# A change to a kernel

A Trainium2 kernel in raw Bass. Each change is traced through the code before it is run; then its result is given, and at the end why.

## The inputs

From the reference program:

~~~python
kernel_name = 'mk_dlrm_tower_d1_rec_r8_2b502e'
~~~

The reference program's inputs, by name, type and shape:

~~~text
r_dense_features: float32 [512, 128]
ids: int32 [512, 26]
tbl_0: float32 [12500, 128]
tbl_1: float32 [12500, 128]
tbl_2: float32 [1000, 128]
tbl_3: float32 [125000, 128]
tbl_4: float32 [1250, 128]
tbl_5: float32 [12500, 128]
tbl_6: float32 [1250, 128]
tbl_7: float32 [12500, 128]
tbl_8: float32 [1250, 128]
tbl_9: float32 [12500, 128]
tbl_10: float32 [1000, 128]
tbl_11: float32 [12500, 128]
tbl_12: float32 [1000, 128]
tbl_13: float32 [1000, 128]
tbl_14: float32 [1250, 128]
tbl_15: float32 [1000, 128]
tbl_16: float32 [1000, 128]
tbl_17: float32 [12500, 128]
tbl_18: float32 [1250, 128]
tbl_19: float32 [12500, 128]
tbl_20: float32 [1250, 128]
tbl_21: float32 [1250, 128]
tbl_22: float32 [1250, 128]
tbl_23: float32 [1250, 128]
tbl_24: float32 [1000, 128]
tbl_25: float32 [1000, 128]
W_top1: float32 [607, 512]
b_top1: float32 [512]
W_top2: float32 [512, 256]
b_top2: float32 [256]
W_top3: float32 [256, 1]
~~~

## The kernel

This version passes the check below.

~~~python
from contextlib import ExitStack
import numpy as np
import concourse.bass as bass
from concourse import mybir
F32 = mybir.dt.float32
F32R = mybir.dt.float32r
I16 = mybir.dt.int16
I32 = mybir.dt.int32
ALU = mybir.AluOpType
ACT = mybir.ActivationFunctionType
P = 128
BATCH = 512
D = 128
TABLES = 26
SLOTS = TABLES + 1
SLOT_PITCH = 32
HID1, HID2 = 512, 256
TILES = BATCH // P
EARLY, LATE = 6, 6
RESIDENT = EARLY + LATE
GATHERED = TABLES - RESIDENT
COLUMNS = LATE + GATHERED
FIRST_SLOT = 1 + EARLY
FIRST_GROUPS = [(0, 4), (4, 4), (8, 4), (12, 4), (16, 4)]
LATER_GROUPS = [(6, 4), (10, 4), (14, 3), (17, 2), (19, 1)]
NG = 5
T_BANKS = 3
PAIRS = [(r, r + 1) for r in range(0, RESIDENT, 2)]
EARLY_PAIRS = EARLY // 2
RAW_PAIRS = 3
SPLIT_PAIRS = 2
MASKS = 6
AHEAD = 3
QUADS = 4
MATMULS = P // QUADS
HALF = (SLOTS - 1) // 2
ROW_PITCH = 40
K_ROWS = 9
K_PAIRS = K_ROWS * HALF
K_TILES = SLOTS // K_ROWS
EARLY_GROUPS = {0: [0], 1: [1, 2]}
WITHIN_GROUP, WITHIN_STEP = 3, 4
MASKS_AHEAD = 3
WARM_UP, WARM_KEEP = 4, 8
KNOWN_ON_DVE = 6
B1, B2, W3, ROW_ID = 0, HID1 // P, HID1 // P + HID2 // P, HID1 // P + 2 * (HID2 // P)
W1D, W1P, W2, W_END = 0, 2 * HID1, (2 + K_TILES) * HID1, (2 + K_TILES) * HID1 + (HID1 // P) * HID2
def build(nc, dense_t, ids, early_ids, late_ids, early, late, gathered, weights, columns, out):
    n_rows = [a.shape[1] // (2 * D) for a in early for _ in range(2)] + [t.shape[0] // P for t in late]
    assert all(n_rows[a] == n_rows[b] for a, b in PAIRS)
    kinds = sorted(set(n_rows))
    row_id = {n: ROW_ID + sum(kinds[:i]) for i, n in enumerate(kinds)}
    most = max(n_rows)
    first_step = [sum(n_rows[a] for a, _ in PAIRS[:b]) for b in range(len(PAIRS) + 1)]
    single = n_rows[0]
    assert AHEAD <= single and 2 * MASKS > single
    def masks_to(step):
        return step + min(step, single)
    with ExitStack() as ctx:
        def sb(name, shape, dt=F32):
            return ctx.enter_context(nc.sbuf_tensor(name, shape, dt))
        def sem(name):
            return ctx.enter_context(nc.semaphore(name))
        ids_sb = sb("ids_sb", [P, ids.shape[1]], I32)
        emb = sb("emb", [P, COLUMNS + GATHERED, D])
        ident = sb("ident", [P, P])
        table = sb("table", [P, RAW_PAIRS, 2 * most * D])
        high = sb("high", [P, SPLIT_PAIRS, 2 * most * D], F32R)
        low = sb("low", [P, SPLIT_PAIRS, 2 * most * D], F32R)
        ids_h = sb("ids_h", [P, RESIDENT, BATCH], I16)
        id_rows = sb("id_rows", [EARLY, BATCH], I16)
        id_exact = sb("id_exact", [EARLY, BATCH], F32R)
        row_of = sb("row_of", [EARLY, EARLY, P], F32R)
        mask = sb("mask", [P, MASKS, 2, BATCH], F32R)
        known = sb("known", [D, 1 + RESIDENT, BATCH])
        xT = sb("xT", [D, MATMULS, QUADS, SLOT_PITCH])
        inter_s = sb("inter_s", [P, SLOTS * (ROW_PITCH + 1) + 1])
        pairs_s = sb("pairs_s", [P, K_TILES, K_PAIRS])
        pairs = sb("pairs", [P, K_TILES, P])
        w_sb = sb("w_sb", [P, W_END])
        w1_sum = sb("w1_sum", [P, HID1])
        col_sb = sb("col_sb", [P, columns.shape[1]])
        h1 = sb("h1", [P, HID1 // P, P])
        h2 = sb("h2", [P, HID2 // P, P])
        table_load = sb("table_load", [1, 2])
        y_row = sb("y_row", [1, BATCH])
        prod = ctx.enter_context(nc.psum_tensor("prod", [P, MATMULS, SLOT_PITCH], F32))
        half_bank = [prod[:, h * MATMULS // 2:(h + 1) * MATMULS // 2, :].rearrange("p j g -> p (j g)")
                     for h in range(2)]
        bank = [ctx.enter_context(nc.psum_tensor(f"bank{i}", [P, 512], F32)) for i in range(6)]
        l1_bank = [bank[0], bank[1]]
        pt_bank = [bank[2], half_bank[0], half_bank[1]]
        y_bank = bank[2]
        t_bank = [bank[3], bank[4], bank[5]]
        l2_bank = half_bank
        id_bank = t_bank + [y_bank] + l1_bank
        look_banks = [half_bank, l1_bank, half_bank] * 2
        s_ids = sem("s_ids")
        s_early_ids = sem("s_early_ids")
        s_late_ids = sem("s_late_ids")
        s_id_exact = sem("s_id_exact")
        s_row_of = sem("s_row_of")
        s_spread = sem("s_spread")
        s_ids_h = sem("s_ids_h")
        s_table = [sem(f"s_table{i}") for i in range(1 + len(PAIRS))]
        s_dense = sem("s_dense")
        s_w = sem("s_w")
        s_col = sem("s_col")
        s_gather_first = [sem(f"s_gather_first{g}") for g in range(NG)]
        s_gather = [[sem(f"s_gather{i}_{g}") for g in range(NG)] for i in range(2)]
        s_first = sem("s_first")
        s_zero = sem("s_zero")
        s_ident = sem("s_ident")
        s_w1sum = sem("s_w1sum")
        s_mask = sem("s_mask")
        s_used = sem("s_used")
        s_high = sem("s_high")
        s_low = sem("s_low")
        s_known = sem("s_known")
        s_ready_act = sem("s_ready_act")
        s_tr = sem("s_tr")
        s_pack = [sem(f"s_pack{g}") for g in range(NG)]
        s_prod = sem("s_prod")
        s_blk = sem("s_blk")
        s_wrap = sem("s_wrap")
        s_pick = [sem(f"s_pick{k}") for k in range(K_TILES)]
        s_ptr = sem("s_ptr")
        s_pair = [sem(f"s_pair{k}") for k in range(K_TILES)]
        s_l1 = sem("s_l1")
        s_h1_act = sem("s_h1_act")
        s_h1_dve = sem("s_h1_dve")
        s_l2 = sem("s_l2")
        s_h2_act = sem("s_h2_act")
        s_h2_dve = sem("s_h2_dve")
        s_l3 = sem("s_l3")
        s_y = sem("s_y")
        s_out = sem("s_out")
        blocks = inter_s[:, 0:SLOTS * ROW_PITCH].rearrange("s (g f) -> s g f", f=ROW_PITCH)
        def part_of(part, slots, r):
            n = n_rows[r] * D
            return part[:, r // 2 % slots, r % 2 * n:(r % 2 + 1) * n]
        def raw(r):
            return part_of(table, RAW_PAIRS, r)
        def split(part, r):
            return part_of(part, SPLIT_PAIRS, r)
        def samples(b):
            return slice(0 if b < EARLY_PAIRS else P, BATCH)
        def looked(r):
            n = BATCH - samples(r // 2).start
            return look_banks[r // 2][r % 2][:, 0:n]
        def made(step, b):
            return mask[:, step % MASKS, :, samples(b)]
        def made_single(r, k):
            i = r * single + k
            return mask[:, i // 2 % MASKS, i % 2, :]
        def partners(k):
            first = (ROW_PITCH + 1) * K_ROWS * k + 1
            rows = inter_s[:, first:first + K_ROWS * (ROW_PITCH + 1)]
            return rows.rearrange("s (g f) -> s g f", g=K_ROWS)[:, :, 0:HALF]
        def picked(k):
            return pairs_s[:, k, :].rearrange("s (g f) -> s g f", g=K_ROWS)
        def slots(first, n):
            return xT[:, :, :, first:first + n].rearrange("d j q f -> d q j f")
        def group_bank(g):
            return t_bank[g % T_BANKS]
        def groups(t):
            return LATER_GROUPS if t else FIRST_GROUPS
        def pack(t, g):
            first, n = groups(t)[g]
            return (slots(FIRST_SLOT + first, n),
                    group_bank(g)[:, 0:n * P].rearrange("d (f q j) -> d q j f", f=n, q=QUADS))
        def pack_known(t, first, n):
            return (slots(first, n), known[:, first:first + n, t * P:(t + 1) * P].rearrange(
                "d f (q j) -> d q j f", q=QUADS))
        def pack_looked(r):
            return (slots(1 + r, 1), looked(r)[:, 0:P].rearrange("d (f q j) -> d q j f", f=1, q=QUADS))
        def keep_looked(r):
            return known[:, 1 + r, samples(r // 2)], looked(r)
        def rows(t, c):
            return emb[:, c if t % 2 == 0 else COLUMNS - LATE + c, :]
        def w1_pairs(k):
            return w_sb[0:K_PAIRS, W1P + k * HID1:W1P + (k + 1) * HID1]
        block = ctx.enter_context(nc.Block())
        @block.sync
        def _(sp):
            sp.dma_start(ids_sb[:], ids).then_inc(s_ids, 16)
            n = single * D
            for r in range(2):
                sp.dma_start(raw(r), early[0][:, r * n:(r + 1) * n]).then_inc(s_table[r], 16)
            for b in range(1, EARLY_PAIRS):
                sp.dma_start(table[:, b, 0:2 * n_rows[2 * b] * D], early[b]).then_inc(s_table[1 + b], 16)
            sp.dma_start(known[:, 0, :], dense_t).then_inc(s_dense, 16)
            sp.dma_start(w_sb[:], weights).then_inc(s_w, 16)
            sp.dma_start(ids_h[:, EARLY:, :], late_ids.partition_broadcast(P)).then_inc(s_late_ids, 16)
            for r in range(EARLY, RESIDENT):
                sp.wait_ge(s_low, 2 * (r // 2 - RAW_PAIRS) + 2)
                sp.dma_start(raw(r), late[r - EARLY].rearrange("(p k) d -> p (k d)", p=P)
                             ).then_inc(s_table[1 + r // 2], 16)
            sp.wait_ge(s_y, 1 + TILES)
            sp.dma_start(out.rearrange("b o -> o b"), y_row[:]).then_inc(s_out, 16)
            sp.wait_ge(s_out, 16)
        @block.gpsimd
        def _(pool):
            nc.gpsimd.memset(ident[:], 0.0).then_inc(s_zero, 1)
            pool.wait_ge(s_zero, 1)
            nc.gpsimd.affine_select(out=ident[:], in_=ident[:], compare_op=ALU.not_equal, fill=1.0, base=0,
                                    pattern=[[-1, P]], channel_multiplier=1).then_inc(s_ident, 1)
            pool.wait_ge(s_ids, 16)
            for t in range(TILES):
                column = COLUMNS + (t - 1) * GATHERED - LATE if t else 0
                for g, (first, n) in enumerate(groups(t)):
                    if t >= 2:
                        turned = [h for h, (c, m) in enumerate(groups(t - 2)) if c < first + n]
                        pool.wait_ge(s_tr, NG * (t - 2) + turned[-1] + 1)
                    for c in range(first, first + n):
                        nc.gpsimd.indirect_dma_start(
                            out=rows(t, c), out_offset=None, in_=gathered[c],
                            in_offset=bass.IndirectOffsetOnAxis(ap=ids_sb[:, column + c:column + c + 1], axis=0),
                        ).then_inc(s_gather[t % 2][g] if t else s_gather_first[g], 16)
        @block.tensor
        def _(pe):
            def look_up_first():
                for r in range(2):
                    pe.wait_ge(s_high, r + 1)
                    for k in range(single):
                        pe.wait_ge(s_mask, r * single + k + 1)
                        nc.tensor.matmul(looked(r), split(high, r)[:, k * D:(k + 1) * D], made_single(r, k),
                                         start=(k == 0), stop=False)
                        if k == AHEAD - 1:
                            pe.wait_ge(s_low, r + 1)
                        for i in range(0 if k == AHEAD - 1 else k, k + 1) if k >= AHEAD - 1 else ():
                            nc.tensor.matmul(looked(r), split(low, r)[:, i * D:(i + 1) * D], made_single(r, i),
                                             start=False, stop=(i == single - 1)).then_inc(s_used, 1)
            def look_up(b, within=None):
                n = n_rows[2 * b]
                for k in range(n):
                    step = first_step[b] + k
                    pe.wait_ge(s_mask, masks_to(step + 1))
                    if k == 0:
                        pe.wait_ge(s_high, 2 * b + 2)
                    for r in PAIRS[b]:
                        for part in (high, low):
                            if k == 0 and part is low:
                                pe.wait_ge(s_low, r + 1)
                            mm = nc.tensor.matmul(looked(r), split(part, r)[:, k * D:(k + 1) * D],
                                                  made(step, b)[:, r % 2, :],
                                                  start=(k == 0 and part is high),
                                                  stop=(k == n - 1 and part is low))
                    mm.then_inc(s_used, 1)
                    if within and k == WITHIN_STEP:
                        within()
            def turn(t, g):
                first, n = groups(t)[g]
                for i in range(n):
                    mm = nc.tensor.transpose(group_bank(g)[:, i * P:(i + 1) * P], rows(t, first + i), ident[:])
                mm.then_inc(s_tr, 1)
            def turn_first(g):
                if g >= T_BANKS:
                    pe.wait_ge(s_pack[g - T_BANKS], 1)
                pe.wait_ge(s_gather_first[g], 16 * FIRST_GROUPS[g][1])
                turn(0, g)
            def turn_next(p, some):
                def bank_free(g):
                    if g >= T_BANKS:
                        pe.wait_ge(s_pack[g - T_BANKS], p + 1)
                with nc.tensor.If(p == 2):
                    for g in some:
                        bank_free(g)
                        pe.wait_ge(s_gather[0][g], 16 * LATER_GROUPS[g][1])
                        turn(2, g)
                with nc.tensor.Else():
                    with nc.tensor.If(p < TILES):
                        for g in some:
                            bank_free(g)
                            pe.wait_ge(s_gather[1][g], (p + 1) * (8 * LATER_GROUPS[g][1]))
                            turn(1, g)
            def layer1(n, weights, x, last):
                return nc.tensor.matmul(l1_bank[n // 2][:, (n % 2) * P:(n % 2 + 1) * P],
                                        weights[:, n * P:(n + 1) * P], x,
                                        start=(weights is w1_sum and n % 2 == 0), stop=last,
                                        skip_group_check=True)
            def dense_part(samples):
                for n in range(HID1 // P):
                    layer1(n, w1_sum, known[:, 0, samples], False)
            def keep_busy(n):
                for _ in range(n):
                    nc.tensor.matmul(half_bank[1][:, 0:P], ident[:], ident[:], start=True, stop=True)
            pe.wait_ge(s_ident, 1)
            keep_busy(WARM_UP)
            pe.wait_ge(s_row_of, 1)
            pe.wait_ge(s_id_exact, 1)
            for r in range(EARLY):
                nc.tensor.matmul(id_bank[r][:], row_of[:, r, :], id_exact[:], start=True, stop=True
                                 ).then_inc(s_spread, 1)
            keep_busy(WARM_KEEP)
            look_up_first()
            pe.wait_ge(s_ids_h, EARLY)
            for g in EARLY_GROUPS[0]:
                turn_first(g)
            look_up(1)
            for g in EARLY_GROUPS[1]:
                turn_first(g)
            pe.wait_ge(s_known, 2)
            look_up(2, within=lambda: turn_first(WITHIN_GROUP))
            pe.wait_ge(s_known, 4)
            pe.wait_ge(s_w1sum, 1)
            dense_part(slice(0, P))
            turn_first(NG - 1)
            with nc.tensor.Fori(1, TILES + 1) as p:
                pe.wait_ge(s_ready_act, p)
                pe.wait_ge(s_pack[NG - 1], p)
                for i in range(MATMULS):
                    for q in range(QUADS):
                        x = xT[:, i, q, 0:SLOTS]
                        mm = nc.tensor.matmul(prod[SLOT_PITCH * q:SLOT_PITCH * q + SLOTS, i, 0:SLOTS], x, x,
                                              start=True, stop=True)
                mm.then_inc(s_prod, 1)
                for k in range(K_TILES):
                    pe.wait_ge(s_pick[k], p)
                    if k == 0:
                        pe.wait_ge(s_y, p)
                    nc.tensor.transpose(pt_bank[k][0:K_PAIRS, 0:P], pairs_s[:, k, :],
                                        ident[:]).then_inc(s_ptr, 1)
                    if k == 0:
                        turn_next(p, (0, 1))
                pe.wait_ge(s_pair[0], p)
                for n in range(HID1 // P):
                    layer1(n, w1_pairs(0), pairs[0:K_PAIRS, 0, :], False)
                for n in range(HID1 // P):
                    for k in range(1, K_TILES):
                        if n == 0:
                            pe.wait_ge(s_pair[k], p)
                        mm = layer1(n, w1_pairs(k), pairs[0:K_PAIRS, k, :], k == K_TILES - 1)
                    if n % 2:
                        mm.then_inc(s_l1, 1)
                turn_next(p, (2, 3))
                for half in range(2):
                    pe.wait_ge((s_h1_act, s_h1_dve)[half], p)
                    for m in range(HID2 // P):
                        for c in (2 * half, 2 * half + 1):
                            first = W2 + c * HID2 + m * P
                            mm = nc.tensor.matmul(l2_bank[m][:, 0:P], w_sb[:, first:first + P], h1[:, c, :],
                                                  start=(c == 0), stop=(c == HID1 // P - 1))
                        if half == 1:
                            mm.then_inc(s_l2, 1)
                for m in range(HID2 // P):
                    pe.wait_ge((s_h2_act, s_h2_dve)[m], p)
                    mm = nc.tensor.matmul(y_bank[0:1, 0:P], col_sb[:, W3 + m:W3 + m + 1],
                                          h2[:, m, :], start=(m == 0), stop=(m == HID2 // P - 1))
                mm.then_inc(s_l3, 1)
                with nc.tensor.If(p == 1):
                    for b in range(EARLY_PAIRS, len(PAIRS)):
                        if b == EARLY_PAIRS + 2:
                            pe.wait_ge(s_known, 6)
                        look_up(b)
                    pe.wait_ge(s_known, 8)
                with nc.tensor.If(p < TILES):
                    dense_part(bass.ds((p % TILES) * P, P))
                turn_next(p, (4,))
        @block.vector
        def _(dve):
            def pack_group(t, g):
                dve.wait_ge(s_tr, t * NG + g + 1)
                nc.vector.tensor_copy(*pack(t, g)).then_inc(s_pack[g], 1)
            def mask_first(r, k):
                i = r * single + k
                if i >= 2 * MASKS:
                    dve.wait_ge(s_used, i - 2 * MASKS + 1)
                row = row_id[single] + k
                nc.vector.tensor_scalar(made_single(r, k), ids_h[:, r, :], col_sb[:, row:row + 1], None,
                                        ALU.is_equal).then_inc(s_mask, 1)
            def make_mask(b, k):
                step = first_step[b] + k
                if step >= MASKS:
                    dve.wait_ge(s_used, masks_to(step - MASKS + 1))
                row = row_id[n_rows[2 * b]] + k
                nc.vector.tensor_scalar(made(step, b), ids_h[:, 2 * b:2 * b + 2, samples(b)],
                                        col_sb[:, row:row + 1], None, ALU.is_equal).then_inc(s_mask, 1)
            def lower_part(r):
                b = r // 2
                if b >= SPLIT_PAIRS:
                    dve.wait_ge(s_used, masks_to(first_step[b - SPLIT_PAIRS + 1]))
                dve.wait_ge(s_high, r + 1)
                nc.vector.tensor_tensor(split(low, r), raw(r), split(high, r).bitcast(F32),
                                        ALU.subtract).then_inc(s_low, 1)
            def take_and_keep_last(b):
                dve.wait_ge(s_used, masks_to(first_step[b + 1]))
                nc.vector.tensor_copy(*pack_looked(2 * b))
                nc.vector.tensor_copy(*keep_looked(2 * b))
            nc.vector.memset(table_load[:], 0.0).then_inc(s_first, 1)
            dve.wait_ge(s_ident, 1)
            nc.vector.tensor_copy(row_of[:], ident[0:EARLY, 0:EARLY].unsqueeze(2).to_broadcast([EARLY, EARLY, P])
                                  ).then_inc(s_row_of, 1)
            dve.wait_ge(s_early_ids, 16)
            nc.vector.tensor_copy(id_exact[:], id_rows[:]).then_inc(s_id_exact, 1)
            dve.wait_ge(s_col, 16)
            for r in range(2):
                dve.wait_ge(s_ids_h, r + 1)
                for k in range(single):
                    mask_first(r, k)
                    if k == AHEAD - 1:
                        lower_part(r)
            for b in range(1, EARLY_PAIRS):
                dve.wait_ge(s_ids_h, 2 * b + 2)
                for k in range(n_rows[2 * b]):
                    make_mask(b, k)
                    if k in (0, 1):
                        lower_part(2 * b + k)
            dve.wait_ge(s_w, 16)
            nc.vector.tensor_tensor(w1_sum[:], w_sb[:, W1D:W1D + HID1], w_sb[:, W1D + HID1:W1D + 2 * HID1],
                                    ALU.add).then_inc(s_w1sum, 1)
            take_and_keep_last(EARLY_PAIRS - 1)
            pack_group(0, 4)
            late_masks = [(b, k) for b in range(EARLY_PAIRS, len(PAIRS)) for k in range(n_rows[2 * b])]
            lower_part(EARLY)
            lower_part(EARLY + 1)
            dve.wait_ge(s_late_ids, 16)
            for b, k in late_masks[:MASKS_AHEAD]:
                make_mask(b, k)
            for t in range(TILES):
                more = t + 1 < TILES
                dve.wait_ge(s_prod, t + 1)
                if t >= 1:
                    dve.wait_ge(s_pick[1], t)
                for rows in (slice(0, K_ROWS), slice(K_ROWS, SLOTS)):
                    nc.vector.transpose(blocks[:, rows, 0:MATMULS],
                                        prod[:, :, rows].rearrange("p j g -> p g j")).then_inc(s_blk, 1)
                dve.wait_ge(s_blk, 2 * t + 2)
                nc.vector.tensor_copy(blocks[:, SLOTS - HALF:SLOTS, SLOTS:SLOTS + HALF],
                                      blocks[:, SLOTS - HALF:SLOTS, 0:HALF]).then_inc(s_wrap, 1)
                dve.wait_ge(s_wrap, t + 1)
                nc.vector.tensor_copy(picked(2), partners(2)).then_inc(s_pick[2], 1)
                if more:
                    pack_group(t + 1, 0)
                dve.wait_ge(s_ptr, t * K_TILES + 3)
                nc.vector.tensor_copy(pairs[0:K_PAIRS, 2, :], pt_bank[2][0:K_PAIRS, 0:P]).then_inc(s_pair[2], 1)
                if t == 0:
                    lower_part(EARLY + 2)
                elif more:
                    nc.vector.tensor_copy(*pack_known(t + 1, 0, KNOWN_ON_DVE))
                dve.wait_ge(s_l1, t * 2 + 2)
                for n in (2, 3):
                    h = nc.vector.tensor_scalar(h1[:, n, :], l1_bank[1][:, (n - 2) * P:(n - 1) * P],
                                                col_sb[:, B1 + n:B1 + n + 1], 0.0, ALU.add, ALU.max)
                h.then_inc(s_h1_dve, 1)
                if more:
                    pack_group(t + 1, 2)
                dve.wait_ge(s_l2, t * 2 + 2)
                nc.vector.tensor_scalar(h2[:, 1, :], l2_bank[1][:, 0:P], col_sb[:, B2 + 1:B2 + 2], 0.0,
                                        ALU.add, ALU.max).then_inc(s_h2_dve, 1)
                if t == 0:
                    lower_part(EARLY + 3)
                    for b, k in late_masks[MASKS_AHEAD:]:
                        make_mask(b, k)
                        if b == len(PAIRS) - 2 and k in (4, 6):
                            lower_part(RESIDENT - 2 + (k - 4) // 2)
                    take_and_keep_last(len(PAIRS) - 1)
                if more:
                    pack_group(t + 1, 4)
        @block.scalar
        def _(act):
            def pack_group(t, g):
                act.wait_ge(s_tr, t * NG + g + 1)
                nc.scalar.copy(*pack(t, g)).then_inc(s_ready_act if g == 3 and t >= 2 else s_pack[g], 1)
            def keep(b):
                act.wait_ge(s_used, masks_to(first_step[b + 1]))
                for r in PAIRS[b]:
                    nc.scalar.copy(*keep_looked(r)).then_inc(s_known, 1)
            def take_and_keep_last(b):
                act.wait_ge(s_used, masks_to(first_step[b + 1]))
                nc.scalar.copy(*pack_looked(2 * b + 1))
                nc.scalar.copy(*keep_looked(2 * b + 1)).then_inc(s_ready_act, 1)
            def upper_parts(b):
                if b >= SPLIT_PAIRS:
                    act.wait_ge(s_used, masks_to(first_step[b - SPLIT_PAIRS + 1]))
                for r in PAIRS[b]:
                    if b == 0:
                        act.wait_ge(s_table[r], 16)
                    else:
                        act.wait_ge(s_table[1 + b], 16 if b < EARLY_PAIRS else 32)
                    nc.scalar.copy(split(high, r), raw(r)).then_inc(s_high, 1)
            def spread_ids(r):
                act.wait_ge(s_spread, r + 1)
                nc.scalar.copy(ids_h[:, r, :], id_bank[r][:]).then_inc(s_ids_h, 1)
            act.dma_start(id_rows[:], early_ids).then_inc(s_early_ids, 16)
            act.dma_start(col_sb[:], columns).then_inc(s_col, 16)
            act.wait_ge(s_first, 1)
            nc.scalar.activation(table_load[0:1, 1:2], table_load[0:1, 0:1], ACT.Relu).then_inc(s_y, 1)
            act.wait_ge(s_col, 16)
            for r in range(2):
                spread_ids(r)
            upper_parts(0)
            for r in range(2, EARLY):
                spread_ids(r)
            upper_parts(1)
            keep(0)
            upper_parts(2)
            pack_group(0, 0)
            keep(1)
            for g in (1, 2, 3):
                pack_group(0, g)
            act.wait_ge(s_dense, 16)
            act.wait_ge(s_known, 4)
            nc.scalar.copy(*pack_known(0, 0, 1 + EARLY - 2))
            upper_parts(3)
            take_and_keep_last(EARLY_PAIRS - 1)
            upper_parts(4)
            for t in range(TILES):
                more = t + 1 < TILES
                for k in (0, 1):
                    if k == 0:
                        act.wait_ge(s_blk, 2 * t + 1)
                    else:
                        act.wait_ge(s_wrap, t + 1)
                    nc.scalar.copy(picked(k), partners(k)).then_inc(s_pick[k], 1)
                for k in (0, 1):
                    act.wait_ge(s_ptr, t * K_TILES + k + 1)
                    nc.scalar.copy(pairs[0:K_PAIRS, k, :], pt_bank[k][0:K_PAIRS, 0:P]).then_inc(s_pair[k], 1)
                if more:
                    pack_group(t + 1, 1)
                if t == 0:
                    act.wait_ge(s_pack[4], 1)
                    nc.scalar.copy(*pack_known(1, 0, 1 + EARLY))
                elif more:
                    nc.scalar.copy(*pack_known(t + 1, KNOWN_ON_DVE, 1 + RESIDENT - KNOWN_ON_DVE))
                act.wait_ge(s_l1, t * 2 + 1)
                for n in (0, 1):
                    h = nc.scalar.activation(h1[:, n, :], l1_bank[0][:, n * P:(n + 1) * P], ACT.Relu,
                                             bias=col_sb[:, B1 + n:B1 + n + 1])
                h.then_inc(s_h1_act, 1)
                if more:
                    pack_group(t + 1, 3)
                act.wait_ge(s_l2, t * 2 + 1)
                nc.scalar.activation(h2[:, 0, :], l2_bank[0][:, 0:P], ACT.Relu,
                                     bias=col_sb[:, B2:B2 + 1]).then_inc(s_h2_act, 1)
                act.wait_ge(s_l3, t + 1)
                nc.scalar.copy(y_row[0:1, t * P:(t + 1) * P], y_bank[0:1, 0:P]).then_inc(s_y, 1)
                if t == 0:
                    keep(EARLY_PAIRS)
                    upper_parts(5)
                    keep(EARLY_PAIRS + 1)
                    act.wait_ge(s_known, 8)
                    nc.scalar.copy(*pack_known(1, 1 + EARLY, LATE - 2))
                    take_and_keep_last(len(PAIRS) - 1)
def kernel(**inputs):
    import concourse.bacc as bacc
    from concourse.bass_utils import run_bass_kernel_spmd
    tables = [np.asarray(inputs[f"tbl_{f}"]) for f in range(TABLES)]
    by_size = sorted(range(TABLES), key=lambda f: tables[f].shape[0])
    small = by_size[:RESIDENT]
    large = sorted(by_size[RESIDENT:])
    feature = [0] + [f + 1 for f in small + large]
    def padded(a, rows):
        return np.pad(a, ((0, rows - a.shape[0]), (0, 0)))
    per_part = {f: -(-tables[f].shape[0] // P) for f in small}
    resident = {f: padded(tables[f], P * per_part[f]) for f in small}
    row_of = {}
    for a in range(SLOTS):
        for b in range(a + 1, SLOTS):
            row_of[a, b] = D + len(row_of)
    order = []
    for g in range(SLOTS):
        for k in range(1, HALF + 1):
            a, b = feature[g], feature[(g + k) % SLOTS]
            order.append(row_of[min(a, b), max(a, b)])
    w1 = np.asarray(inputs["W_top1"])
    w2 = np.asarray(inputs["W_top2"])
    pair_rows = w1[order].reshape(K_TILES, K_PAIRS, HID1)
    ids = np.asarray(inputs["ids"])
    per_tile = ids.reshape(TILES, P, TABLES)
    columns = [np.asarray(inputs[name]).reshape(-1, P).T for name in ("b_top1", "b_top2", "W_top3")]
    row_id = [np.arange(P * n, dtype=np.float32).reshape(P, n) for n in sorted(set(per_part.values()))]
    arrays = {
        "dense_t": np.asarray(inputs["r_dense_features"]).T,
        "ids": np.concatenate([per_tile[0][:, small[EARLY:] + large]] + [per_tile[t][:, large] for t in range(1, TILES)],
                              axis=1),
        "early_ids": ids[:, small[:EARLY]].T.astype(np.int16),
        "late_ids": ids[:, small[EARLY:]].T.astype(np.int16),
        **{f"early{b}": np.concatenate([resident[f].reshape(P, -1) for f in small[2 * b:2 * b + 2]], axis=1)
           for b in range(EARLY_PAIRS)},
        **{f"late{i}": resident[f] for i, f in enumerate(small[EARLY:])},
        **{f"tbl_{f}": tables[f] for f in large},
        "weights": np.concatenate([w1[:D], w1[w1.shape[0] - D:]] + [padded(k, P) for k in pair_rows]
                                  + list(w2.reshape(-1, P, HID2)), axis=1),
        "columns": np.concatenate(columns + row_id, axis=1),
    }
    nc = bacc.Bacc("TRN2", target_bir_lowering=False, num_devices=1)
    sent, aps = {}, {}
    for name, a in arrays.items():
        a = np.ascontiguousarray(a)
        sent[f"in_{name}"] = a
        aps[name] = nc.dram_tensor(f"in_{name}", a.shape, mybir.dt.from_np(a.dtype), kind="ExternalInput").ap()
    out = nc.dram_tensor("out_y", (BATCH, 1), F32, kind="ExternalOutput").ap()
    late = [aps[f"late{i}"] for i in range(LATE)]
    build(nc, aps["dense_t"], aps["ids"], aps["early_ids"], aps["late_ids"],
          [aps[f"early{b}"] for b in range(EARLY_PAIRS)], late, late + [aps[f"tbl_{f}"] for f in large],
          aps["weights"], aps["columns"], out)
    r = run_bass_kernel_spmd(nc, [sent], core_ids=[0])
    return r.results[0]["out_y"]
~~~

## The check

Each version is built for the chip and then run in the instruction-level simulator with its race detector on. The run must end, and the outputs must be finite and agree with the reference within bounds. A version can fail by a data race, a semaphore race, a deadlock, NaN or inf, wrong values, a read of memory that it has not written, or a refusal by the build. The simulator fills memory that was never written with NaN and refuses most reads of bytes that still belong to an earlier tile.

## Change 1, to the kernel above

~~~diff
--- before.py
+++ after.py
@@ -16,13 +16,13 @@
 SLOT_PITCH = 32
 HID1, HID2 = 512, 256
 TILES = BATCH // P
-EARLY, LATE = 6, 6
+EARLY, LATE = 8, 4
 RESIDENT = EARLY + LATE
 GATHERED = TABLES - RESIDENT
 COLUMNS = LATE + GATHERED
 FIRST_SLOT = 1 + EARLY
-FIRST_GROUPS = [(0, 4), (4, 4), (8, 4), (12, 4), (16, 4)]
-LATER_GROUPS = [(6, 4), (10, 4), (14, 3), (17, 2), (19, 1)]
+FIRST_GROUPS = [(0, 4), (4, 4), (8, 4), (12, 4), (16, 2)]
+LATER_GROUPS = [(4, 4), (8, 4), (12, 3), (15, 2), (17, 1)]
 NG = 5
 T_BANKS = 3
 PAIRS = [(r, r + 1) for r in range(0, RESIDENT, 2)]
@@ -38,14 +38,14 @@
 K_ROWS = 9
 K_PAIRS = K_ROWS * HALF
 K_TILES = SLOTS // K_ROWS
-EARLY_GROUPS = {0: [0], 1: [1, 2]}
-WITHIN_GROUP, WITHIN_STEP = 3, 4
+EARLY_GROUPS = [[0], [1], [2, 3], []]
+SPREAD = 6
 MASKS_AHEAD = 3
-WARM_UP, WARM_KEEP = 4, 8
+WARM_UP, WARM_KEEP = 2, 4
 KNOWN_ON_DVE = 6
 B1, B2, W3, ROW_ID = 0, HID1 // P, HID1 // P + HID2 // P, HID1 // P + 2 * (HID2 // P)
 W1D, W1P, W2, W_END = 0, 2 * HID1, (2 + K_TILES) * HID1, (2 + K_TILES) * HID1 + (HID1 // P) * HID2
-def build(nc, dense_t, ids, early_ids, late_ids, early, late, gathered, weights, columns, out):
+def build(nc, dense_t, ids, spread_ids, other_ids, early, late, gathered, weights, columns, out):
     n_rows = [a.shape[1] // (2 * D) for a in early for _ in range(2)] + [t.shape[0] // P for t in late]
     assert all(n_rows[a] == n_rows[b] for a, b in PAIRS)
     kinds = sorted(set(n_rows))
@@ -68,9 +68,9 @@
         high = sb("high", [P, SPLIT_PAIRS, 2 * most * D], F32R)
         low = sb("low", [P, SPLIT_PAIRS, 2 * most * D], F32R)
         ids_h = sb("ids_h", [P, RESIDENT, BATCH], I16)
-        id_rows = sb("id_rows", [EARLY, BATCH], I16)
-        id_exact = sb("id_exact", [EARLY, BATCH], F32R)
-        row_of = sb("row_of", [EARLY, EARLY, P], F32R)
+        id_rows = sb("id_rows", [SPREAD, BATCH], I16)
+        id_exact = sb("id_exact", [SPREAD, BATCH], F32R)
+        row_of = sb("row_of", [SPREAD, SPREAD, P], F32R)
         mask = sb("mask", [P, MASKS, 2, BATCH], F32R)
         known = sb("known", [D, 1 + RESIDENT, BATCH])
         xT = sb("xT", [D, MATMULS, QUADS, SLOT_PITCH])
@@ -93,11 +93,11 @@
         y_bank = bank[2]
         t_bank = [bank[3], bank[4], bank[5]]
         l2_bank = half_bank
-        id_bank = t_bank + [y_bank] + l1_bank
-        look_banks = [half_bank, l1_bank, half_bank] * 2
+        id_bank = l1_bank + t_bank + [y_bank]
+        look_banks = [l1_bank, half_bank, l1_bank, half_bank, [t_bank[0], t_bank[2]], half_bank]
         s_ids = sem("s_ids")
-        s_early_ids = sem("s_early_ids")
-        s_late_ids = sem("s_late_ids")
+        s_spread_ids = sem("s_spread_ids")
+        s_other_ids = sem("s_other_ids")
         s_id_exact = sem("s_id_exact")
         s_row_of = sem("s_row_of")
         s_spread = sem("s_spread")
@@ -118,6 +118,7 @@
         s_low = sem("s_low")
         s_known = sem("s_known")
         s_ready_act = sem("s_ready_act")
+        s_ready_dve = sem("s_ready_dve")
         s_tr = sem("s_tr")
         s_pack = [sem(f"s_pack{g}") for g in range(NG)]
         s_prod = sem("s_prod")
@@ -188,10 +189,12 @@
             for r in range(2):
                 sp.dma_start(raw(r), early[0][:, r * n:(r + 1) * n]).then_inc(s_table[r], 16)
             for b in range(1, EARLY_PAIRS):
-                sp.dma_start(table[:, b, 0:2 * n_rows[2 * b] * D], early[b]).then_inc(s_table[1 + b], 16)
-            sp.dma_start(known[:, 0, :], dense_t).then_inc(s_dense, 16)
+                if b == RAW_PAIRS:
+                    sp.dma_start(ids_h[:, SPREAD:, :], other_ids.partition_broadcast(P)).then_inc(s_other_ids, 16)
+                    sp.dma_start(known[:, 0, :], dense_t).then_inc(s_dense, 16)
+                    sp.wait_ge(s_low, 2)
+                sp.dma_start(table[:, b % RAW_PAIRS, 0:2 * n_rows[2 * b] * D], early[b]).then_inc(s_table[1 + b], 16)
             sp.dma_start(w_sb[:], weights).then_inc(s_w, 16)
-            sp.dma_start(ids_h[:, EARLY:, :], late_ids.partition_broadcast(P)).then_inc(s_late_ids, 16)
             for r in range(EARLY, RESIDENT):
                 sp.wait_ge(s_low, 2 * (r // 2 - RAW_PAIRS) + 2)
                 sp.dma_start(raw(r), late[r - EARLY].rearrange("(p k) d -> p (k d)", p=P)
@@ -231,7 +234,7 @@
                         for i in range(0 if k == AHEAD - 1 else k, k + 1) if k >= AHEAD - 1 else ():
                             nc.tensor.matmul(looked(r), split(low, r)[:, i * D:(i + 1) * D], made_single(r, i),
                                              start=False, stop=(i == single - 1)).then_inc(s_used, 1)
-            def look_up(b, within=None):
+            def look_up(b):
                 n = n_rows[2 * b]
                 for k in range(n):
                     step = first_step[b] + k
@@ -247,8 +250,6 @@
                                                   start=(k == 0 and part is high),
                                                   stop=(k == n - 1 and part is low))
                     mm.then_inc(s_used, 1)
-                    if within and k == WITHIN_STEP:
-                        within()
             def turn(t, g):
                 first, n = groups(t)[g]
                 for i in range(n):
@@ -289,40 +290,39 @@
             keep_busy(WARM_UP)
             pe.wait_ge(s_row_of, 1)
             pe.wait_ge(s_id_exact, 1)
-            for r in range(EARLY):
+            for r in range(SPREAD):
                 nc.tensor.matmul(id_bank[r][:], row_of[:, r, :], id_exact[:], start=True, stop=True
                                  ).then_inc(s_spread, 1)
             keep_busy(WARM_KEEP)
             look_up_first()
-            pe.wait_ge(s_ids_h, EARLY)
-            for g in EARLY_GROUPS[0]:
-                turn_first(g)
-            look_up(1)
-            for g in EARLY_GROUPS[1]:
-                turn_first(g)
-            pe.wait_ge(s_known, 2)
-            look_up(2, within=lambda: turn_first(WITHIN_GROUP))
-            pe.wait_ge(s_known, 4)
+            pe.wait_ge(s_ids_h, SPREAD)
+            for b in range(EARLY_PAIRS):
+                if b >= 2:
+                    pe.wait_ge(s_known, 2 * b - 2)
+                if b >= 1:
+                    look_up(b)
+                for g in EARLY_GROUPS[b]:
+                    turn_first(g)
+            pe.wait_ge(s_known, 6)
             pe.wait_ge(s_w1sum, 1)
             dense_part(slice(0, P))
             turn_first(NG - 1)
             with nc.tensor.Fori(1, TILES + 1) as p:
                 pe.wait_ge(s_ready_act, p)
-                pe.wait_ge(s_pack[NG - 1], p)
+                pe.wait_ge(s_ready_dve, p)
                 for i in range(MATMULS):
                     for q in range(QUADS):
                         x = xT[:, i, q, 0:SLOTS]
                         mm = nc.tensor.matmul(prod[SLOT_PITCH * q:SLOT_PITCH * q + SLOTS, i, 0:SLOTS], x, x,
                                               start=True, stop=True)
                 mm.then_inc(s_prod, 1)
+                turn_next(p, (0, 1))
                 for k in range(K_TILES):
                     pe.wait_ge(s_pick[k], p)
                     if k == 0:
                         pe.wait_ge(s_y, p)
                     nc.tensor.transpose(pt_bank[k][0:K_PAIRS, 0:P], pairs_s[:, k, :],
                                         ident[:]).then_inc(s_ptr, 1)
-                    if k == 0:
-                        turn_next(p, (0, 1))
                 pe.wait_ge(s_pair[0], p)
                 for n in range(HID1 // P):
                     layer1(n, w1_pairs(0), pairs[0:K_PAIRS, 0, :], False)
@@ -343,25 +343,25 @@
                                                   start=(c == 0), stop=(c == HID1 // P - 1))
                         if half == 1:
                             mm.then_inc(s_l2, 1)
+                with nc.tensor.If(p < TILES):
+                    dense_part(bass.ds((p % TILES) * P, P))
+                turn_next(p, (4,))
+                with nc.tensor.If(p == 1):
+                    pe.wait_ge(s_pack[2], 2)
+                    pe.wait_ge(s_pack[3], 2)
+                    for b in range(EARLY_PAIRS, len(PAIRS)):
+                        look_up(b)
+                    pe.wait_ge(s_known, 8)
                 for m in range(HID2 // P):
                     pe.wait_ge((s_h2_act, s_h2_dve)[m], p)
                     mm = nc.tensor.matmul(y_bank[0:1, 0:P], col_sb[:, W3 + m:W3 + m + 1],
                                           h2[:, m, :], start=(m == 0), stop=(m == HID2 // P - 1))
                 mm.then_inc(s_l3, 1)
-                with nc.tensor.If(p == 1):
-                    for b in range(EARLY_PAIRS, len(PAIRS)):
-                        if b == EARLY_PAIRS + 2:
-                            pe.wait_ge(s_known, 6)
-                        look_up(b)
-                    pe.wait_ge(s_known, 8)
-                with nc.tensor.If(p < TILES):
-                    dense_part(bass.ds((p % TILES) * P, P))
-                turn_next(p, (4,))
         @block.vector
         def _(dve):
             def pack_group(t, g):
                 dve.wait_ge(s_tr, t * NG + g + 1)
-                nc.vector.tensor_copy(*pack(t, g)).then_inc(s_pack[g], 1)
+                nc.vector.tensor_copy(*pack(t, g)).then_inc(s_ready_dve if g == 4 and t != 1 else s_pack[g], 1)
             def mask_first(r, k):
                 i = r * single + k
                 if i >= 2 * MASKS:
@@ -386,12 +386,14 @@
             def take_and_keep_last(b):
                 dve.wait_ge(s_used, masks_to(first_step[b + 1]))
                 nc.vector.tensor_copy(*pack_looked(2 * b))
-                nc.vector.tensor_copy(*keep_looked(2 * b))
+                kept = nc.vector.tensor_copy(*keep_looked(2 * b))
+                if b >= EARLY_PAIRS:
+                    kept.then_inc(s_ready_dve, 1)
             nc.vector.memset(table_load[:], 0.0).then_inc(s_first, 1)
             dve.wait_ge(s_ident, 1)
-            nc.vector.tensor_copy(row_of[:], ident[0:EARLY, 0:EARLY].unsqueeze(2).to_broadcast([EARLY, EARLY, P])
+            nc.vector.tensor_copy(row_of[:], ident[0:SPREAD, 0:SPREAD].unsqueeze(2).to_broadcast([SPREAD, SPREAD, P])
                                   ).then_inc(s_row_of, 1)
-            dve.wait_ge(s_early_ids, 16)
+            dve.wait_ge(s_spread_ids, 16)
             nc.vector.tensor_copy(id_exact[:], id_rows[:]).then_inc(s_id_exact, 1)
             dve.wait_ge(s_col, 16)
             for r in range(2):
@@ -401,22 +403,24 @@
                     if k == AHEAD - 1:
                         lower_part(r)
             for b in range(1, EARLY_PAIRS):
-                dve.wait_ge(s_ids_h, 2 * b + 2)
+                if 2 * b < SPREAD:
+                    dve.wait_ge(s_ids_h, 2 * b + 2)
+                else:
+                    dve.wait_ge(s_other_ids, 16)
+                    dve.wait_ge(s_w, 16)
+                    nc.vector.tensor_tensor(w1_sum[:], w_sb[:, W1D:W1D + HID1], w_sb[:, W1D + HID1:W1D + 2 * HID1],
+                                            ALU.add).then_inc(s_w1sum, 1)
                 for k in range(n_rows[2 * b]):
                     make_mask(b, k)
                     if k in (0, 1):
                         lower_part(2 * b + k)
-            dve.wait_ge(s_w, 16)
-            nc.vector.tensor_tensor(w1_sum[:], w_sb[:, W1D:W1D + HID1], w_sb[:, W1D + HID1:W1D + 2 * HID1],
-                                    ALU.add).then_inc(s_w1sum, 1)
-            take_and_keep_last(EARLY_PAIRS - 1)
-            pack_group(0, 4)
             late_masks = [(b, k) for b in range(EARLY_PAIRS, len(PAIRS)) for k in range(n_rows[2 * b])]
             lower_part(EARLY)
             lower_part(EARLY + 1)
-            dve.wait_ge(s_late_ids, 16)
             for b, k in late_masks[:MASKS_AHEAD]:
                 make_mask(b, k)
+            take_and_keep_last(EARLY_PAIRS - 1)
+            pack_group(0, 4)
             for t in range(TILES):
                 more = t + 1 < TILES
                 dve.wait_ge(s_prod, t + 1)
@@ -448,15 +452,14 @@
                 dve.wait_ge(s_l2, t * 2 + 2)
                 nc.vector.tensor_scalar(h2[:, 1, :], l2_bank[1][:, 0:P], col_sb[:, B2 + 1:B2 + 2], 0.0,
                                         ALU.add, ALU.max).then_inc(s_h2_dve, 1)
-                if t == 0:
-                    lower_part(EARLY + 3)
-                    for b, k in late_masks[MASKS_AHEAD:]:
-                        make_mask(b, k)
-                        if b == len(PAIRS) - 2 and k in (4, 6):
-                            lower_part(RESIDENT - 2 + (k - 4) // 2)
-                    take_and_keep_last(len(PAIRS) - 1)
                 if more:
                     pack_group(t + 1, 4)
+                if t == 0:
+                    for i, (b, k) in enumerate(late_masks[MASKS_AHEAD:]):
+                        make_mask(b, k)
+                        if i == 2:
+                            lower_part(EARLY + 3)
+                    take_and_keep_last(len(PAIRS) - 1)
         @block.scalar
         def _(act):
             def pack_group(t, g):
@@ -479,32 +482,35 @@
                     else:
                         act.wait_ge(s_table[1 + b], 16 if b < EARLY_PAIRS else 32)
                     nc.scalar.copy(split(high, r), raw(r)).then_inc(s_high, 1)
-            def spread_ids(r):
+            def spread_row(r):
                 act.wait_ge(s_spread, r + 1)
                 nc.scalar.copy(ids_h[:, r, :], id_bank[r][:]).then_inc(s_ids_h, 1)
-            act.dma_start(id_rows[:], early_ids).then_inc(s_early_ids, 16)
             act.dma_start(col_sb[:], columns).then_inc(s_col, 16)
+            act.dma_start(id_rows[:], spread_ids).then_inc(s_spread_ids, 16)
             act.wait_ge(s_first, 1)
             nc.scalar.activation(table_load[0:1, 1:2], table_load[0:1, 0:1], ACT.Relu).then_inc(s_y, 1)
             act.wait_ge(s_col, 16)
             for r in range(2):
-                spread_ids(r)
+                spread_row(r)
             upper_parts(0)
-            for r in range(2, EARLY):
-                spread_ids(r)
+            for r in range(2, SPREAD):
+                spread_row(r)
             upper_parts(1)
             keep(0)
             upper_parts(2)
             pack_group(0, 0)
             keep(1)
-            for g in (1, 2, 3):
-                pack_group(0, g)
+            upper_parts(3)
+            pack_group(0, 1)
+            keep(2)
+            upper_parts(4)
+            pack_group(0, 2)
+            pack_group(0, 3)
             act.wait_ge(s_dense, 16)
-            act.wait_ge(s_known, 4)
+            act.wait_ge(s_known, 6)
             nc.scalar.copy(*pack_known(0, 0, 1 + EARLY - 2))
-            upper_parts(3)
             take_and_keep_last(EARLY_PAIRS - 1)
-            upper_parts(4)
+            upper_parts(5)
             for t in range(TILES):
                 more = t + 1 < TILES
                 for k in (0, 1):
@@ -519,8 +525,8 @@
                 if more:
                     pack_group(t + 1, 1)
                 if t == 0:
-                    act.wait_ge(s_pack[4], 1)
-                    nc.scalar.copy(*pack_known(1, 0, 1 + EARLY))
+                    act.wait_ge(s_ready_dve, 1)
+                    nc.scalar.copy(*pack_known(1, 0, EARLY - 2))
                 elif more:
                     nc.scalar.copy(*pack_known(t + 1, KNOWN_ON_DVE, 1 + RESIDENT - KNOWN_ON_DVE))
                 act.wait_ge(s_l1, t * 2 + 1)
@@ -533,15 +539,14 @@
                 act.wait_ge(s_l2, t * 2 + 1)
                 nc.scalar.activation(h2[:, 0, :], l2_bank[0][:, 0:P], ACT.Relu,
                                      bias=col_sb[:, B2:B2 + 1]).then_inc(s_h2_act, 1)
-                act.wait_ge(s_l3, t + 1)
-                nc.scalar.copy(y_row[0:1, t * P:(t + 1) * P], y_bank[0:1, 0:P]).then_inc(s_y, 1)
                 if t == 0:
+                    nc.scalar.copy(*pack_known(1, EARLY - 2, 3))
                     keep(EARLY_PAIRS)
-                    upper_parts(5)
-                    keep(EARLY_PAIRS + 1)
                     act.wait_ge(s_known, 8)
                     nc.scalar.copy(*pack_known(1, 1 + EARLY, LATE - 2))
                     take_and_keep_last(len(PAIRS) - 1)
+                act.wait_ge(s_l3, t + 1)
+                nc.scalar.copy(y_row[0:1, t * P:(t + 1) * P], y_bank[0:1, 0:P]).then_inc(s_y, 1)
 def kernel(**inputs):
     import concourse.bacc as bacc
     from concourse.bass_utils import run_bass_kernel_spmd
@@ -574,8 +579,8 @@
         "dense_t": np.asarray(inputs["r_dense_features"]).T,
         "ids": np.concatenate([per_tile[0][:, small[EARLY:] + large]] + [per_tile[t][:, large] for t in range(1, TILES)],
                               axis=1),
-        "early_ids": ids[:, small[:EARLY]].T.astype(np.int16),
-        "late_ids": ids[:, small[EARLY:]].T.astype(np.int16),
+        "spread_ids": ids[:, small[:SPREAD]].T.astype(np.int16),
+        "other_ids": ids[:, small[SPREAD:]].T.astype(np.int16),
         **{f"early{b}": np.concatenate([resident[f].reshape(P, -1) for f in small[2 * b:2 * b + 2]], axis=1)
            for b in range(EARLY_PAIRS)},
         **{f"late{i}": resident[f] for i, f in enumerate(small[EARLY:])},
@@ -592,7 +597,7 @@
         aps[name] = nc.dram_tensor(f"in_{name}", a.shape, mybir.dt.from_np(a.dtype), kind="ExternalInput").ap()
     out = nc.dram_tensor("out_y", (BATCH, 1), F32, kind="ExternalOutput").ap()
     late = [aps[f"late{i}"] for i in range(LATE)]
-    build(nc, aps["dense_t"], aps["ids"], aps["early_ids"], aps["late_ids"],
+    build(nc, aps["dense_t"], aps["ids"], aps["spread_ids"], aps["other_ids"],
           [aps[f"early{b}"] for b in range(EARLY_PAIRS)], late, late + [aps[f"tbl_{f}"] for f in large],
           aps["weights"], aps["columns"], out)
     r = run_bass_kernel_spmd(nc, [sent], core_ids=[0])
~~~

### Trace

1. Hunks in order.
 - Constants: `EARLY, LATE = 8, 4`, so COLUMNS = 18, FIRST_SLOT = 9 and GATHERED stays 14. Groups are re-cut. `SPREAD = 6`. Warm-up is shortened.
 - Buffers: `id_rows`, `id_exact`, `row_of` are sized by SPREAD (6, as before).
 - PSUM: `id_bank` begins with `l1_bank`. `look_banks` becomes l1, half, l1, half, [t0, t2], half.
 - Semaphores: `s_ready_dve` is new; two others are renamed.
 - SP: early pair 3 is loaded into table slot 0 after `s_low` 2; ids and dense DMAs move.
 - PE: one loop over early pairs; `turn_next(p, (0, 1))` moves ahead of the picks; dense part, group 4 and late look-ups move ahead of layer 3.
 - DVE: w1_sum moves into pair 3; late masks come after `pack_group(1, 4)`; increments change.
 - ACT: the order of `upper_parts`, `keep` and packs changes; `y_row` comes after the late work.
 - Host: id arrays are split at SPREAD.

2. Shapes. FIRST_GROUPS sums to 4+4+4+4+2 = 18 and LATER_GROUPS to 14, covering columns 4..17. Slots run 9..26 for tile 0 and 13..26 later. `rows(1, 17)` is 14+17 = 31 of 32 emb columns. For t = 1 the id column is 18-4+4 = 18, the first one after tile 0's 18. `other_ids` has 12-6 = 6 rows for `ids_h[:, 6:]`. All agree, and emb shrinks.

3. Is the table ring safe? Pair 3 overwrites slot 0 after `sp.wait_ge(s_low, 2)`, and `lower_part` itself waits `s_high`, so both readers of pair 0 are done. Late r = 8, 9 wait `s_low` 4 (slot 1, pair 1); r = 10, 11 wait 6 (slot 2, pair 2). `s_table[4]` reaches 16; `s_table[5]` and `[6]` reach 32, as `upper_parts` expects. The weights DMA is queued after the `s_low` 2 wait, which DVE meets before its `s_w` wait, so there is no cycle.

4. Spread and early banks. `look_up_first` writes l1_bank[0] and [1] after `s_high` 1 and 2. ACT runs `upper_parts(0)` after both `spread_row` copies out of those banks. `turn_first(0)` reuses bank[3] after `s_ids_h` 6. Pair 2 writes l1 after `s_known` 2 (keep(0)); pair 3 writes half after `s_known` 4 (keep(1)); `dense_part` writes l1 after `s_known` 6 (keep(2)). These close.

5. Dense operand: PE reads `known[:, 0]` with no direct `s_dense` wait. It waits `s_w1sum`, hence `s_w`, and the dense DMA precedes the weights on SP's queue. The Trainium skill says completion is not FIFO there. The edited kernel leaves the same two DMAs in the same relative order on the same queue, so the change adds no new exposure; whether the checker reports it is not shown.

6. ACT/PE progress before the loop. ACT: upper(2) on pair 0 used, pack 0 on `s_tr` 1, keep(1), upper(3), pack 1 on `s_tr` 2, keep(2), upper(4), packs 2 and 3. PE makes turn 0, pair 1, turn 1, pair 2, turns 2 and 3 (turn 3 needs `s_pack[0]`, already given), pair 3. DVE's `lower_part(8)` needs pair 2 used and `s_high` 9, and its first three late masks need pair 3 partly used; PE's pair 3 needs only earlier DVE work. No cycle.

7. Semaphore counts. `s_ready_dve`: tile 0's group 4 gives 1; `take_and_keep_last(5)` gives 2 (tile 1's group 4 goes to `s_pack[4]`); tiles 2 and 3 give 3 and 4. `s_ready_act`: 1 from pair 3, 2 from pair 5, then group 3 of tiles 2 and 3. `s_known`: 6 early, 8 after keep(4). All match p = 1..4.

8. The moved `turn_next(p, (0, 1))`: t_bank[0] was last read by group 3 or by keep(4), both ahead of `s_ready_act` p; t_bank[1] by group 4, ahead of `s_ready_dve` p. xT writes by DVE follow `s_prod`; those by ACT follow `s_blk`. `pack_known(1, 0, 6)`, `(1, 6, 3)` and `(1, 9, 2)` plus two looked slots cover 0..12; known 7 comes from DVE and is covered by `act.wait_ge(s_ready_dve, 1)`.

9. Pair 4 writes t_bank[0] and t_bank[2]. `s_pack[2]` 2 and `s_pack[3]` 2 say tile 1's groups 2 and 3 have left those banks. Closed.

10. Pair 5 writes half_bank, which is also `l2_bank`. Who has finished reading layer 2? At p = 1 PE writes `l2_bank[m]` and increments `s_l2`. ACT then reads `l2_bank[0]` in `nc.scalar.activation(h2[:, 0, :], l2_bank[0][:, 0:P], ...).then_inc(s_h2_act, 1)`; DVE reads `l2_bank[1]`. Formerly PE waited `s_h2_act` and `s_h2_dve` for layer 3 before any late look-up. Now those waits stand after `look_up(b)` for b = 4 and 5.

11. What else might order it? Following PE's waits on ACT and DVE from `s_l2` to pair 5's first matmul:
 - `turn_next(1, (4,))`: `s_pack[1]` 2, ACT's pack of group 1, before the activation.
 - `s_pack[2]` 2: DVE.
 - `s_pack[3]` 2: ACT's `pack_group(1, 3)`, which stands just before `act.wait_ge(s_l2, ...)`, so before the activation.
 - `s_mask`: DVE's remaining masks, after DVE's own h2. This covers l2_bank[1] only.
 - `s_high` 10 and 12: `upper_parts(4)` and `(5)`, both now ahead of ACT's tile loop.
 - `s_low`: `lower_part(8)` and `(9)`, DVE, which wait only `s_used` and `s_high`.

12. Does DVE inherit ACT's progress past h2? After its h2, DVE waits `s_tr` for group 4, `s_used`, and `s_high` 12. None is incremented by ACT after the activation. The old `s_known` 6 wait between look-ups, which would have followed keep(3) on ACT, is deleted; the new `s_known` 8 stands after both pairs.

13. So `looked(10)`, that is half_bank[0][:, 0:384], is written with `start=True` while nothing orders it after ACT's read of half_bank[0][:, 0:128]. Pair 4's matmuls usually take longer than the activation, so values may well come out right, but duration is not an order. If ACT is late, the same bank and quadrants are touched by PE and ACT at once.

14. Remaining place: layer 3 in `y_bank` comes after the look-ups and still waits `s_h2_*`; the `y_row` copy waits `s_l3`, and PE's next transpose waits `s_y` p. ACT's keep(4) and take-last need only look-ups that precede layer 3, so no deadlock arises.

15. Weighing: counts, indices, rings and progress close. The open item is pair 5's write of half_bank[0] against ACT's layer-2 read, a missing edge on every schedule, whatever the timing. The forecast is a data race on PSUM, reported by the race detector.

Verdict before the run: it fails with a data race (chance of passing: 8 in 100).

### Result

The version failed with a data race.

~~~text
PsumBankConflict: PSUM bank conflict (core 0): PE WRITE(prod) and the earlier Activation READ(prod) both use PSUM bank 0, partitions 0-31, and nothing orders them: the earlier instruction is Activation instruction #44 and engine PE is only synchronized with Activation instructions through #43.
Prior Instruction I-1219 : ACT Activation wait:S[s_l2]>=1 out=[dt.float32@h2_set:[[256, 128], [1, 128]]] in=[dt.float32@prod_set:[[1024, 128], [1, 128]], dt.float32@col_sb_set+4:[[26, 128], [1, 1]], 1, 0] func=ActivationFunctionType.Relu  update:S[s_h2_act]++1
Current Instruction I-829 :  PE Matmult wait:S[s_high]>=12 out=[dt.float32@prod_set:[[1024, 128], [1, 384]]] in=[dt.float32r@mask_set+128:[[6144, 128], [1, 384]], dt.float32r@high_set+2560:[[5120, 128], [1, 128]]] start_tensor_calc=True stop_tensor_calc=False tile_size=(128, 128) tile_position=(0, 0) 
~~~

## Trying a fix

Step 13 found it: Matmult I-829, waiting `s_high` 12, opens pair 5 in half_bank[0] (`prod`, bank 0), while Activation #44, I-1219, reads that bank and PE knows ACT only through #43. A repair can supply `s_h2_act` 1 before pair 5; pair 4 uses other banks and needs none.

~~~diff
--- before.py
+++ after.py
@@ -351,4 +351,6 @@
                     pe.wait_ge(s_pack[3], 2)
                     for b in range(EARLY_PAIRS, len(PAIRS)):
+                        if b == EARLY_PAIRS + 1:
+                            pe.wait_ge(s_h2_act, 1)
                         look_up(b)
                     pe.wait_ge(s_known, 8)
~~~

The activation itself increments `s_h2_act`, so pair 5 starts after its read; half_bank[1] is already covered by the masks that DVE makes after its own `h2`. ACT's activation needs only `s_l2` and earlier work, so the wait cannot close a cycle, and the next increment needs the second layer 2, after this wait. The remaining risk is a later fault that the first report hid in the moved look-ups or the `s_ready_dve` counts; recounting shows none. Chance of passing: 84 in 100.

The patched version passed the check.

The run confirms that the one missing order was ACT's `h2` read before pair 5. It does not settle step 5's `known[:, 0]` path on a chip, where `pe.wait_ge(s_dense, 16)` before the first `dense_part` would supply the direct order, and the patched version was not run on a chip. The patch cures the fault. It gives up only pair 5's freedom to start before that activation; pair 4 keeps its own.

## Why change 1 failed

Two engines may not use one PSUM bank and quadrant without an order between them; the Trainium skill's PSUM page gives this rule. Before the change, layer 3's waits on `s_h2_act` and `s_h2_dve` stood ahead of every late look-up and supplied it. On a chip an overlap would raise a collision and spoil the read; pair 4's matmuls leave ACT time to finish first, but time is not an order (not run).

The trace in hindsight. The forecast was right. Steps 10 to 13 decided it, and they hold: the message confirms the pair of accesses that they name. Step 5's doubt, `known[:, 0]` read behind `s_w1sum` rather than `s_dense`, is settled for the checker only: the patched version keeps that path and passed. The skill's DMA page says that completion is not FIFO per issuing engine, and the patched version was not run on a chip.

To carry over. When work that reuses a PSUM bank is moved ahead of a stage, list the waits of that stage and check whether one of them was the only order behind another engine's read or write of that bank.
